# A change to a kernel

A Trainium2 kernel in raw Bass for eight cores. Each change is traced through the code before it is run; then its result is given, and at the end why.

## The inputs

The reference program's inputs, by name, type and shape, before any split over the cores:

~~~text
L0_attn_x: float32 [8, 2048, 2048]
L0_attn_Wi: float32 [128, 2048]
L0_attn_Wo: float32 [2048, 128]
L0_attn_A_log: float32 [128, 16]
L0_attn_Wb: float32 [16, 128]
L0_attn_Wc: float32 [16, 128]
L0_attn_Wdt: float32 [128, 128]
L0_attn_b_dt: float32 [128]
L0_attn_Wg: float32 [128, 2048]
L0_ffn_w_norm: float32 [2048]
L0_ffn_w_gv: float32 [16384, 2048]
L0_ffn_w_out: float32 [2048, 8192]
~~~

## The kernel

This version passes the check below. Parts that the changes do not touch are left out, as marked.

~~~python
import contextlib
import numpy as np
import concourse.bass as bass
import concourse.mybir as mybir
from concourse.bass_utils import run_bass_kernel_spmd
F32 = mybir.dt.float32
BF16 = mybir.dt.bfloat16
FP8 = mybir.dt.float8e4
FP16 = mybir.dt.float16
ALU = mybir.AluOpType
AF = mybir.ActivationFunctionType
AX = mybir.AxisListType
S = 2048
D = 2048
NSC = 128
KST = 16
H = 8192
TS = 512
NTS = S // TS
DC = D // 128
HC = H // 128
NT = S // 128
HALF = S // 2
EPS = 1e-5
QB = 127.0
MAGIC = 12582912.0
RING = 5
class Queue:
    def __init__(self, stack, nc, name):
        self.h = stack.enter_context(nc.semaphore(name))
        self.n = 0
        self.items = []
        self.seen = {}
    def wait(self, *tokens):
        for tok in tokens:
            if tok is None:
                continue
            h, v = tok
            if self.seen.get(id(h), 0) >= v:
                continue
            self.seen[id(h)] = v
            self.items.append((None, h, v))
    def do(self, fn, count=True):
        if count:
            self.n += 1
        self.items.append((fn, self.h if count else None, 1))
        return (self.h, self.n)
    def dma(self, slot, fn):
        slot.n += 16
        self.items.append((fn, slot.h, 16))
        return (slot.h, slot.n)
    def emit(self, eng):
        for fn, h, v in self.items:
            if fn is None:
                eng.wait_ge(h, v)
            else:
                r = fn(eng)
                if h is not None:
                    r.then_inc(h, v)
class Slot:
    def __init__(self, stack, nc, name):
        self.h = stack.enter_context(nc.semaphore(name))
        self.n = 0
def build_program():
    nc = bass.Bass("TRN2", target_bir_lowering=False)
    st = contextlib.ExitStack()
    def din(name, shape):
        return nc.dram_tensor(name, shape, F32, kind="ExternalInput").ap()
    xq = din("xq", [NTS, 4, 128, 4 * TS])
    xn = din("xn", [NT, 128, D])
# ... lines 71 to 81 left out
    out = nc.dram_tensor("out", [NT, 128, D], F32, kind="ExternalOutput").ap()
    u_sp = nc.dram_tensor("u_sp", [NT, HC // 2, 128, 256], F32, kind="Internal").ap()
    y_sp = nc.dram_tensor("y_sp", [NSC, S], F32, kind="Internal").ap()
    wo_sp = nc.dram_tensor("wo_sp", [NSC, D], BF16, kind="Internal").ap()
    qo_sp = nc.dram_tensor("qo_sp", [HC, 128, D // 2], BF16, kind="Internal").ap()
    pe = Queue(st, nc, "sPE")
    dv = Queue(st, nc, "sDVE")
    ac = Queue(st, nc, "sACT")
    po = Queue(st, nc, "sPOOL")
    sp = Queue(st, nc, "sSP")
    def slot(name):
        return Slot(st, nc, name)
    def sb(stack, name, shape, dt, side="left"):
        return stack.enter_context(nc.sbuf_tensor(name, shape, dt, side=side))
    def ps(stack, name, shape, dt=F32):
        return stack.enter_context(nc.psum_tensor(name, shape, dt))
# ... lines 98 to 102 left out
    epsc = sb(st, "epsc", [128, 1], F32)
    nega = sb(st, "nega", [NSC, KST], F32)
# ... lines 105 to 113 left out
    SUM, SSQ, MU, MU2, VAR, SD, RS, V1, V2, SD2, RI, GM, HM, RH, SR, SUMB = range(16)
    def col(kind, i, n=1):
        return st1[:, kind * NT + i:kind * NT + i + n]
    sQ = contextlib.ExitStack()
    q1 = sb(sQ, "q1", [128, NTS * DC * TS], FP16)
    NHALF = 5
# ... lines 120 to 126 left out
    NFRONT = 2 + 16 + 1 + 2 * HC - 2
    rcount = [-NFRONT % RING]
    def ring_load(src):
        s = rcount[0] % RING
        rcount[0] += 1
        ap = rap[s]
        sp.wait(*rfree[s])
        tok = sp.dma(rslot[s], lambda e: e.dma_start(out=ap, in_=src))
        rfree[s] = []
        return s, ap, tok
    one = [slot(f"ld{i}") for i in range(4)]
    sA = contextlib.ExitStack()
    sB = contextlib.ExitStack()
    wo_s = sb(sA, "wo_s", [NSC, D], BF16)
    wi_s = sb(sB, "wi_s", [128, DC * NSC], BF16, "right")
    wg_s = sb(sB, "wg_s", [128, DC * NSC], BF16, "right")
    wdt_s = sb(sB, "wdt_s", [NSC, NSC], BF16, "right")
    wdt_f = sb(sB, "wdt_f", [NSC, NSC], F32, "right")
    wbc_f = sb(sB, "wbc_f", [NSC, 2 * KST], F32, "right")
    wbc_b = sb(sB, "wbc_b", [NSC, 2 * KST], BF16, "right")
    alog_s = sb(sB, "alog_s", [NSC, KST], F32, "right")
    carry = sb(sB, "carry", [NSC, KST], F32, "right")
    zbf = sb(sB, "zbf", [NSC, 2 * TS], BF16, "right")
    gsil = sb(sB, "gsil", [NSC, 2 * TS], F32, "right")
    dt_s = sb(sB, "dt_s", [NSC, 2 * TS], F32, "right")
    w_s = sb(sB, "w_s", [NSC, 2 * TS], F32, "right")
    sp2 = sb(sB, "sp2", [NSC, TS], F32, "right")
    ak = sb(sB, "ak", [NSC, 2 * TS], F32, "right")
    uk = sb(sB, "uk", [NSC, 2 * TS], F32, "right")
    stk = sb(sB, "stk", [NSC, 2 * TS], F32, "right")
    pk = sb(sB, "pk", [NSC, 2 * TS], F32, "right")
    yf = sb(sB, "yf", [NSC, TS], F32, "right")
    ybf = sb(sA, "ybf", [NSC, 2 * TS], BF16)
    NX = 3
    res = sb(sA, "res", [128, NX * D], F32)
    qb = sb(sA, "qb", [128, 2 * D], BF16)
    wnb = sb(sA, "wnb", [128, D], F32)
    pA = contextlib.ExitStack()
    pz = ps(pA, "pz", [NSC, TS])
    pg = ps(pA, "pg", [NSC, TS])
    pb = ps(pA, "pb", [NSC, TS])
    pc = ps(pA, "pc", [NSC, TS])
    py = ps(pA, "py", [NSC, TS])
    pwo = ps(pA, "pwo", [128, 2 * TS])
    ptr = ps(pA, "ptr", [128, D // 2], BF16)
    xslot = [slot(f"xn{i}") for i in range(NX)]
    def chain(*fns):
        for f in fns:
            t = dv.do(f)
            dv.wait(t)
        return t
    t_small = None
    for ap, src in ((wdt_f[:], wdtT), (wbc_f[:, 0:KST], wbT), (wbc_f[:, KST:2 * KST], wcT),
                    (alog_s[:], alog), (bdt_s[:], bdt)):
        t_small = po.dma(one[0], lambda e, ap=ap, src=src: e.dma_start(out=ap, in_=src))
    t_wn = po.dma(one[1], lambda e: e.dma_start(out=wnb[:], in_=wnrep))
    t_one = po.do(lambda e: e.memset(onesf[:], 1.0))
    po.wait(t_one)
    t_idf = po.do(lambda e: e.affine_select(out=identf[:], in_=onesf[:], pattern=[[-1, 128]],
                                            compare_op=ALU.is_equal, fill=0.0, base=0,
                                            channel_multiplier=1))
    po.wait(t_idf)
    t_idb = po.do(lambda e: e.tensor_copy(out=identb[:], in_=identf[:]))
    t_magp = dv.do(lambda e: e.memset(magp[:], MAGIC))
    t_mag = dv.do(lambda e: e.memset(magn[:], -MAGIC))
    t_eps = dv.do(lambda e: e.memset(epsc[:], EPS))
    t_car = dv.do(lambda e: e.memset(carry[:], 0.0))
    def cast_in(src, out):
        s, ap, tok = ring_load(src)
        dv.wait(tok)
        t = dv.do(lambda e: e.tensor_copy(out=out, in_=ap))
        rfree[s].append(t)
        return t
    g_tiles = [(j, h) for j in range(2, HC) for h in (1, 0)] + [(0, 0), (1, 0), (0, 1), (1, 1)]
    g_next = [0]
    w_tok = {}
    t_absd, t_absa = [None], [None]
    def abs_act(n=1):
        for _ in range(n):
            i = g_next[0]
            if i >= len(g_tiles) - 2:
                return
            g_next[0] += 1
            s, ap, tok = ring_load(wgvt[g_tiles[i]])
            ac.wait(tok)
            t_absa[0] = ac.do(lambda e, ap=ap, i=i: e.activation(out=ap, in_=ap, func=AF.Abs,
                                                     accum_out=accg[:, i:i + 1]))
            rfree[s].append(t_absa[0])
    def abs_dve(n=1, keep=False):
        for _ in range(n):
            i = g_next[0]
            if i >= len(g_tiles) - (0 if keep else 2):
                return
            g_next[0] += 1
            s, ap, tok = ring_load(wgvt[g_tiles[i]])
            dv.wait(tok)
            t_absd[0] = dv.do(lambda e, ap=ap, i=i: e.tensor_reduce(
                out=accg[:, i:i + 1], in_=ap, axis=AX.X, op=ALU.add, apply_absolute_value=True))
            if keep:
                w_tok[g_tiles[i]] = (s, ap, tok)
            else:
                rfree[s].append(t_absd[0])
    t_cast, t_zg, t_zb, t_gs, t_dtm, t_dt, t_w, t_sp = {}, {}, {}, {}, {}, {}, {}, {}
    def half(buf, q):
        return buf[:, (q % 2) * TS:(q % 2 + 1) * TS]
    xbf = q1[:].bitcast(BF16)
    def xq_cast(q, c):
        o = xbf[:, (q * DC + 4 * c) * TS:(q * DC + 4 * c + 4) * TS]
        t_cast[(q, c)] = cast_in(xq[q, c], o)
    def zg_mm(q, c):
        pe.wait(t_cast[(q, c)], t_wib, t_wgb)
        if c == 0:
            pe.wait(t_w.get(q - 1), t_dt.get(q - 1))
        for k in range(4 * c, 4 * c + 4):
            for dst, w in ((pz, wi_s), (pg, wg_s)):
                t_zg[q] = pe.do(lambda e, dst=dst, w=w, k=k: e.matmul(
                    dst[:], w[:, k * NSC:(k + 1) * NSC],
                    xbf[:, (q * DC + k) * TS:(q * DC + k + 1) * TS],
                    start=(k == 0), stop=(k == DC - 1)), count=(k == DC - 1))
    def zg_out(q):
        ac.wait(t_zg[q], t_pcl.get(q - 2))
        t_zb[q] = ac.do(lambda e: e.copy(out=half(zbf, q), in_=pz[:]))
        ac.wait(t_ybf.get(q - 2))
        t_gs[q] = ac.do(lambda e: e.activation(out=half(gsil, q), in_=pg[:], func=AF.Silu))
        pe.wait(t_zb[q], t_gs[q], t_wdtb)
        t_dtm[q] = pe.do(lambda e: e.matmul(pg[:], wdt_s[:], half(zbf, q), start=True, stop=True))
    def softplus(q):
        d = half(dt_s, q)
        ac.wait(t_dtm[q], t_small, t_akl.get(q - 2))
        ac.do(lambda e: e.activation(out=d, in_=pg[:], func=AF.Relu, bias=bdt_s[:]))
        ac.wait(t_dt.get(q - 1))
        t = ac.do(lambda e: e.activation(out=sp2[:], in_=pg[:], func=AF.Abs, bias=bdt_s[:]))
        ac.wait(t)
        t = ac.do(lambda e: e.activation(out=sp2[:], in_=sp2[:], func=AF.Exp, scale=-1.0))
        if q == 0:
            t_na0 = ac.do(lambda e: e.activation(out=nega[:], in_=alog_s[:], func=AF.Exp))
            dv.wait(t_na0)
            t_na[0] = dv.do(lambda e: e.tensor_scalar_mul(out=nega[:], in0=nega[:], scalar1=-1.0))
        ac.wait(t)
        t_sp[q] = ac.do(lambda e: e.activation(out=sp2[:], in_=sp2[:], func=AF.Ln, bias=1.0))
    def dt_w(q):
        d = half(dt_s, q)
        dv.wait(t_sp[q])
        t_dt[q] = dv.do(lambda e: e.tensor_add(out=d, in0=d, in1=sp2[:]))
        dv.wait(t_dt[q], t_uk.get(16 * q - 17))
        t_w[q] = dv.do(lambda e: e.tensor_mul(out=half(w_s, q), in0=d, in1=pz[:]))
    NSTEP = 4 * KST
    t_ak, t_uk, t_st, t_p, t_pb, t_pc, t_y = {}, {}, {}, {}, {}, {}, {}
    t_na, t_ybf, t_yf, t_pcl, t_akl, t_cy, t_ysp = [None], {}, {}, {}, {}, {}, {}
    def emit_ak(t):
        q, k = divmod(t, KST)
        ac.wait(t_na[0], t_dt[q], t_st.get(t - 2))
        t_ak[t] = ac.do(lambda e: e.activation(out=half(ak, t), in_=half(dt_s, q),
                                               func=AF.Identity, scale=nega[:, k:k + 1],
                                               bias=1.0))
        if k == KST - 1:
            t_akl[q] = t_ak[t]
    def emit_bc(t, dst, c, kept, after):
        q, k = divmod(t, KST)
        pe.wait(t_wbc, t_zb[q], after)
        kept[t] = pe.do(lambda e: e.matmul(
            dst[:], wbc_b[:, c + k:c + k + 1].broadcast_to((NSC, 128)), half(zbf, q),
            start=True, stop=True))
        if k == KST - 1 and c:
            t_pcl[q] = kept[t]
    def emit_uk(t):
        q = t // KST
        dv.wait(t_pb[t], t_w[q])
        t_uk[t] = dv.do(lambda e: e.tensor_mul(out=half(uk, t), in0=half(w_s, q), in1=pb[:]))
    def scan_dve(t):
        q, k = divmod(t, KST)
        dv.wait(t_ak[t], t_uk[t], t_cy.get(t - KST), t_car)
        t_st[t] = dv.do(lambda e: e.tensor_tensor_scan(
            out=half(stk, t), data0=half(ak, t), data1=half(uk, t),
            initial=carry[:, k:k + 1], op0=ALU.mult, op1=ALU.add))
        if t + 1 < NSTEP:
            emit_uk(t + 1)
        dv.wait(t_st[t], t_pc[t], t_y.get(t - 2))
        t_p[t] = dv.do(lambda e: e.tensor_mul(out=half(pk, t), in0=half(stk, t), in1=pc[:]))
        t_cy[t] = dv.do(lambda e: e.tensor_copy(out=carry[:, k:k + 1],
                                                in_=half(stk, t)[:, TS - 1:TS]))
    def scan_pe(t):
        q, k = divmod(t, KST)
        if t + 2 < NSTEP:
            emit_bc(t + 2, pb, 0, t_pb, t_uk[t + 1])
        if t + 1 < NSTEP:
            emit_bc(t + 1, pc, KST, t_pc, t_p[t])
        pe.wait(t_p[t], t_idf)
        if k == 0:
            pe.wait(t_ybf.get(q - 1))
        t_y[t] = pe.do(lambda e: e.matmul(py[:], identf[:], half(pk, t), start=(k == 0),
                                          stop=(k == KST - 1)))
    def y_out(q):
        dv.wait(t_y[16 * q + 15], t_gs[q], t_ysp.get(q - 1))
        t_yf[q] = dv.do(lambda e: e.tensor_mul(out=yf[:], in0=py[:], in1=half(gsil, q)))
        dv.wait(t_yf[q], t_wol.get(q - 2))
        t_ybf[q] = dv.do(lambda e: e.tensor_copy(out=half(ybf, q), in_=yf[:]))
        po.wait(t_yf[q])
        t_ysp[q] = po.dma(one[2], lambda e: e.dma_start(
            out=y_sp[:, q * TS:(q + 1) * TS], in_=yf[:]))
    t_rt = {}
    t_xn, t_s1, t_sq, t_g, t_gm, t_t, t_qb, t_tr, t_ev, t_wol = {}, {}, {}, {}, {}, {}, {}, {}, {}, {}
    def rs(i):
        return res[:, (i % NX) * D:(i % NX + 1) * D]
    def qbi(i):
        return qb[:, (i % 2) * D:(i % 2 + 1) * D]
    def xload(i):
        if i < NT:
            po.wait(t_qb.get(i - NX))
            t_xn[i] = po.dma(xslot[i % NX], lambda e: e.dma_start(out=rs(i), in_=xn[i]))
    def wo_mm(i, h):
        q = i // 4
        pe.wait(t_ybf[q], t_wob, t_s1.get((i, 0) if h else (i - 1, 1)))
        for c in range(2):
            t_wol[(i, h)] = pe.do(lambda e, c=c: e.matmul(
                pwo[:, c * TS:(c + 1) * TS], half(ybf, q)[:, (i % 4) * 128:(i % 4 + 1) * 128],
                wo_s[:, (2 * h + c) * TS:(2 * h + c + 1) * TS], start=True, stop=True),
                count=(c == 1))
        if i % 4 == 3 and h == 1:
            t_wol[q] = t_wol[(i, h)]
    def add_res(i, h):
        r = rs(i)[:, h * 1024:(h + 1) * 1024]
        dv.wait(t_wol[(i, h)], t_xn[i])
        t_s1[(i, h)] = dv.do(lambda e: e.scalar_tensor_tensor(
            out=r, in0=pwo[:], scalar=1.0, in1=r, op0=ALU.mult, op1=ALU.add,
            accum_out=col(SUMB if h else SUM, i)))
    def square(i):
        ac.wait(t_s1[(i, 0)], t_s1[(i, 1)], t_tr.get((i - 2, 1)), t_qb.get(i - 2))
        t_sq[i] = ac.do(lambda e: e.activation(out=qbi(i), in_=rs(i), func=AF.Square,
                                               accum_out=col(SSQ, i)))
    def root(i0, dst, src):
        c = lambda k: col(k, i0, 2)
        ac.wait((dv.h, dv.n), t_eps)
        return ac.do(lambda e: e.activation(out=c(dst), in_=c(src), func=AF.Sqrt, bias=epsc[:]))
    def stats(i0):
        c = lambda k: col(k, i0, 2)
        dv.wait(t_sq[i0], t_sq[i0 + 1])
        chain(lambda e: e.tensor_add(out=c(SUM), in0=c(SUM), in1=c(SUMB)),
              lambda e: e.tensor_scalar_mul(out=c(MU), in0=c(SUM), scalar1=1.0 / D),
              lambda e: e.tensor_mul(out=c(MU2), in0=c(MU), in1=c(MU)),
              lambda e: e.scalar_tensor_tensor(out=c(VAR), in0=c(SSQ), scalar=1.0 / D,
                                               in1=c(MU2), op0=ALU.mult, op1=ALU.subtract))
        t_rt[(i0, 0)] = root(i0, SD, VAR)
    def stats2(i0):
        c = lambda k: col(k, i0, 2)
        dv.wait(t_rt[(i0, 0)])
        chain(lambda e: e.reciprocal(out=c(RS), in_=c(SD)),
              lambda e: e.tensor_mul(out=c(V1), in0=c(VAR), in1=c(RS)),
              lambda e: e.tensor_mul(out=c(V2), in0=c(V1), in1=c(RS)))
        t_rt[(i0, 1)] = root(i0, SD2, V2)
    def g_of(i):
        dv.wait(t_wn)
        t_g[i] = dv.do(lambda e: e.scalar_tensor_tensor(
            out=rs(i), in0=rs(i), scalar=col(MU, i), in1=wnb[:], op0=ALU.subtract, op1=ALU.mult))
        dv.wait(t_g[i])
        t_gm[i] = dv.do(lambda e: e.tensor_reduce(
            out=col(GM, i), in_=rs(i), axis=AX.X, op=ALU.max, apply_absolute_value=True))
    def scales(i0):
        c = lambda k: col(k, i0, 2)
        dv.wait(t_gm[i0 + 1], t_rt[(i0, 1)])
        chain(lambda e: e.reciprocal(out=c(RI), in_=c(SD2)),
              lambda e: e.tensor_mul(out=c(RI), in0=c(RI), in1=c(RS)),
              lambda e: e.tensor_mul(out=c(HM), in0=c(GM), in1=c(RI)),
              lambda e: e.tensor_scalar_max(out=hcl[:, i0:i0 + 2], in0=c(HM), scalar1=EPS),
              lambda e: e.reciprocal(out=c(RH), in_=hcl[:, i0:i0 + 2]),
              lambda e: e.scalar_tensor_tensor(out=c(SR), in0=c(RH), scalar=QB, in1=c(RI),
                                               op0=ALU.mult, op1=ALU.mult))
    def round_dve(i):
        t_t[i] = dv.do(lambda e: e.tensor_scalar(
            out=rs(i), in0=rs(i), scalar1=col(SR, i), scalar2=MAGIC, op0=ALU.mult, op1=ALU.add))
    def round_act(i):
        ac.wait(t_t[i], t_mag, t_tr.get((i - 2, 1)), t_sq[i])
        t_qb[i] = ac.do(lambda e: e.activation(out=qbi(i), in_=rs(i), func=AF.Identity,
                                               bias=magn[:]))
    def trans(i, h):
        pe.wait(t_qb[i], t_idb, t_ev.get((i, 0) if h else (i - 1, 1)))
        for k in range(8):
            t_tr[(i, h)] = pe.do(lambda e, k=k: e.transpose(
                ptr[:, k * 128:(k + 1) * 128],
                qbi(i)[:, (8 * h + k) * 128:(8 * h + k + 1) * 128], identb[:]), count=(k == 7))
    def trans_out(i, h):
        ts, c0 = i // 4, (i % 4) * 128
        o = q1[:, (ts * DC + 8 * h) * TS:(ts * DC + 8 * h + 8) * TS].rearrange(
            "p (k w) -> p k w", k=8)[:, :, c0:c0 + 128]
        ac.wait(t_tr[(i, h)])
        t_ev[(i, h)] = ac.do(lambda e: e.copy(out=o, in_=ptr.ap().rearrange("p (k w) -> p k w",
                                                                            k=8)))
    def tiles(t):
        if t >= 16 and t < 16 + NT * 4:
            g, s = divmod(t - 16, 8)
            a, b = 2 * g, 2 * g + 1
            if s == 0:
                add_res(a, 0)
                wo_mm(a, 1)
            elif s == 1:
                add_res(a, 1)
                wo_mm(b, 0)
                square(a)
            elif s == 2:
                add_res(b, 0)
                wo_mm(b, 1)
            elif s == 3:
                add_res(b, 1)
                square(b)
            elif s == 4:
                stats(a)
                g_of(a)
            elif s == 5:
                stats2(a)
                g_of(b)
            elif s == 6:
                scales(a)
                round_dve(a)
                round_act(a)
                xload(a + NX)
                trans(a, 0)
            elif s == 7:
                round_dve(b)
                round_act(b)
                xload(b + NX)
                trans_out(a, 0)
                trans(a, 1)
                if b + 1 < NT and (b + 1) % 4:
                    wo_mm(b + 1, 0)
        if t >= 24 and (t - 24) % 8 < 3 and (t - 24) // 8 < NT // 2:
            g, s = divmod(t - 24, 8)
            a, b = 2 * g, 2 * g + 1
            if s == 0:
                trans_out(a, 1)
                trans(b, 0)
            elif s == 1:
                trans_out(b, 0)
                trans(b, 1)
            else:
                trans_out(b, 1)
    t_T = {}
    def bsums(p, T):
        B = lambda kh, q: q1[:, ((2 * p + q) * DC + 8 * kh) * TS:
                             ((2 * p + q) * DC + 8 * kh + 8) * TS]
        T1, T2, T3 = (T[:, i * 8 * TS:(i + 1) * 8 * TS] for i in range(3))
        T4 = B(0, 1)
        dv.wait(t_ev[(8 * p + 7, 1)])
        sub = lambda o, x, y: dv.do(lambda e: e.tensor_tensor(out=o, in0=x, in1=y,
                                                              op=ALU.subtract))
        t_T[(p, 3)] = sub(T3, B(1, 1), B(0, 1))
        t_T[(p, 1)] = sub(T1, B(0, 1), B(0, 0))
        dv.wait(t_T[(p, 1)])
        t_T[(p, 2)] = sub(T2, B(1, 1), T1)
        dv.wait(t_T[(p, 2)])
        t_T[(p, 4)] = sub(T4, B(1, 0), T2)
        return {"B11": B(0, 0), "B21": B(1, 0), "B22": B(1, 1), "T1": T1, "T2": T2, "T3": T3,
                "T4": T4}
    for i in range(NX):
        t_xn[i] = None
    t_wib = cast_in(wiT, wi_s[:])
    t_wgb = cast_in(wgT, wg_s[:])
    dv.wait(t_small)
    t_wdtb = dv.do(lambda e: e.tensor_copy(out=wdt_s[:], in_=wdt_f[:]))
# ... lines 485 to 490 left out
    t_wob = cast_in(woT, wo_s[:])
    po.wait(t_wob)
    po.dma(one[2], lambda e: e.dma_start(out=wo_sp, in_=wo_s[:]))
    zg_out(0)
    softplus(0)
    abs_act(2)
    dt_w(0)
    emit_ak(0)
    emit_ak(1)
    emit_bc(0, pb, 0, t_pb, None)
    emit_bc(0, pc, KST, t_pc, None)
    emit_uk(0)
    emit_bc(1, pb, 0, t_pb, t_uk[0])
    for t in range(NSTEP + 16 + 3):
        q, k = divmod(t, KST)
        if t < NSTEP:
            scan_dve(t)
            scan_pe(t)
            if q + 1 < 4:
                if k in (1, 3, 5, 7):
                    xq_cast(q + 1, (k - 1) // 2)
                elif k in (2, 4, 6, 8):
                    zg_mm(q + 1, (k - 2) // 2)
                elif k == 10:
                    zg_out(q + 1)
                elif k == 11:
                    softplus(q + 1)
                elif k == 13:
                    dt_w(q + 1)
        tiles(t)
        if t < NSTEP:
            if k == KST - 1:
                y_out(q)
                wo_mm(4 * q, 0)
            if t + 2 < NSTEP:
                emit_ak(t + 2)
            abs_act(2 if t % 4 == 3 else 1)
            if t % 4 == 1:
                abs_dve(1)
        else:
            abs_act(1)
            abs_dve(1)
        if t == NSTEP + 4:
            dv.wait((ac.h, ac.n), (pe.h, pe.n), (dv.h, dv.n), t_ysp[3])
            sB.close()
            Ta = sb(sQ, "Ta", [128, 3 * 8 * TS], FP16, "right")
            Bop = [bsums(0, Ta), None]
    c1b = sb(sQ, "c1b", [128, S], F32, "right")
    dg = sb(sA, "dg", [128, 2 * TS], F32)
    t_c1, t_cm = [None] * NTS, [None] * NTS
    for b in range(NTS):
        o = dg[:, (b % 2) * TS:(b % 2 + 1) * TS]
        dv.wait(t_cm[b - 2] if b >= 2 else None, (dv.h, dv.n), t_idf)
        for i in range(4):
            t = dv.do(lambda e, o=o, i=i, b=b: e.tensor_scalar(
                out=o[:, i * 128:(i + 1) * 128], in0=identf[:],
                scalar1=hcl[:, 4 * b + i:4 * b + i + 1], scalar2=None, op0=ALU.mult))
        abs_dve(1)
        bank_ = (pb, pc)[b % 2]
        pe.wait(t, t_one, t_c1[b - 2] if b >= 2 else t_uk[NSTEP - 1], t_p[NSTEP - 1])
        t_cm[b] = pe.do(lambda e, o=o, bank_=bank_: e.matmul(bank_[:], onesf[:], o, start=True,
                                                             stop=True))
        abs_act(1)
        ac.wait(t_cm[b])
        t_c1[b] = ac.do(lambda e, b=b, bank_=bank_: e.copy(out=c1b[:, b * TS:(b + 1) * TS],
                                                           in_=bank_[:]))
    abs_act(200)
    abs_dve(2, keep=True)
    dv.wait(t_absa[0], t_absd[0])
    t = dv.do(lambda e: e.tensor_reduce(out=red2[:, 0:1], in_=accg[:], axis=AX.X, op=ALU.add))
    pe.wait(t, t_one, t_s1[(NT - 1, 1)])
    t = pe.do(lambda e: e.matmul(pwo[:, 0:1], onesf[:], red2[:, 0:1], start=True, stop=True))
    dv.wait(t)
    t_mg = chain(lambda e: e.tensor_scalar(out=wsc[:, 0:1], in0=pwo[:, 0:1],
                                           scalar1=1.0 / (2 * H * D), scalar2=EPS,
                                           op0=ALU.mult, op1=ALU.max))
    t_sgv = chain(lambda e: e.reciprocal(out=wsc[:, 1:2], in_=wsc[:, 0:1]))
    t_mq = chain(lambda e: e.tensor_scalar_mul(out=wsc[:, 2:3], in0=wsc[:, 0:1], scalar1=1.0 / QB),
                 lambda e: e.tensor_scalar(out=c1c[:], in0=hcl[:], scalar1=wsc[:, 2:3],
                                           scalar2=None, op0=ALU.mult))
    t_pend = [t_ev[(NT - 1, 1)], t_mq, (pe.h, pe.n), (ac.h, ac.n), t_ysp[3]]
    pA.close()
    sA.close()
    sR.close()
    sF = contextlib.ExitStack()
    Tb = sb(sQ, "Tb", [128, 3 * 8 * TS], FP16, "right")
    Mx = sb(sF, "Mx", [128, S], F32)
    NW = 3
    wop = sb(sF, "wop", [128, NW * 7 * 1024], FP8)
    wa21 = sb(sF, "wa21", [128, 1024], FP8)
    sn = sb(sF, "sn", [128, 4 * TS], F32)
    sg = sb(sF, "sg", [128, 4 * TS], F32)
    NU = 3
    ub = sb(sF, "ub", [128, NU * 2 * TS], F32)
    NO = 4
    qo_t = sb(sF, "qo_t", [128, NO * 1024], FP8)
    pF = contextlib.ExitStack()
    pvg = ps(pF, "pvg", [128, 8 * TS])
    uslot = [slot(f"us{i}") for i in range(NU)]
# ... lines 590 to 592 left out
    hcount = [4]
    def half_load(src):
        s = hcount[0] % NHALF
        hcount[0] += 1
        ap = ring[:, s * 1024:(s + 1) * 1024]
        sp.wait(*hfree[s])
        tok = sp.dma(hslot[s], lambda e: e.dma_start(out=ap, in_=src))
        hfree[s] = []
        return s, ap, tok
    for eng in (dv, pe, ac, po):
        eng.wait(*t_pend)
    AOP = {"A11": 0, "A12": 1, "A22": 2, "S1": 3, "S2": 4, "S3": 5, "S4": 6}
    GATE, VAL = 1, 0
    t_A, t_setend = {}, {}
    def wset(jp, h):
        return (2 * jp + (0 if h == GATE else 1)) % NW
    def aop(jp, h, name):
        c = (wset(jp, h) * 7 + AOP[name]) * 1024
        return wop[:, c:c + 1024]
    def wsrc(jp, h, i):
        return wgvt[2 * jp + i // 2, h][:, (i % 2) * 1024:(i % 2 + 1) * 1024]
    def before(jp, h):
        return t_setend.get((jp - 2, VAL) if h == GATE else (jp - 1, GATE))
    def tern_half(jp, h, i, src=None, eng=None):
        s, ap, tok = src or half_load(wsrc(jp, h, i))
        eng = eng or po
        eng.wait(tok, t_mq)
        t = eng.do(lambda e: e.tensor_scalar(out=ap, in0=ap, scalar1=wsc[:, 1:2], scalar2=MAGIC,
                                             op0=ALU.mult, op1=ALU.add))
        out = aop(jp, h, ("A11", "A12", None, "A22")[i]) if i != 2 else wa21[:]
        ac.wait(t, t_as.get("A21") if i == 2 else None, before(jp, h))
        t_A[(jp, h, i)] = ac.do(lambda e: e.activation(out=out, in_=ap, func=AF.Sign,
                                                       bias=magn[:], saturate=False))
        hfree[s].append(t_A[(jp, h, i)])
    t_as = {}
    def wsums(jp, h):
        A = lambda n: aop(jp, h, n)
        def tt(o, x, y, op):
            t_as[(jp, h, o)] = dv.do(lambda e: e.tensor_tensor(out=A(o), in0=x, in1=y, op=op,
                                                                    saturate=False))
            return t_as[(jp, h, o)]
        dv.wait(before(jp, h), *(t_A[(jp, h, i)] for i in range(4)))
        tt("S3", A("A11"), wa21[:], ALU.subtract)
        t = tt("S1", wa21[:], A("A22"), ALU.add)
        t_as["A21"] = t
        dv.wait(t)
        t = tt("S2", A("S1"), A("A11"), ALU.subtract)
        dv.wait(t)
        tt("S4", A("A12"), A("S2"), ALU.subtract)
    o_abs, t_qo, t_os = {}, {}, {}
    def osrc(i):
        return woutT[i // 2][:, (i % 2) * 1024:(i % 2 + 1) * 1024]
    def abs_half(i):
        s, ap, tok = half_load(osrc(i))
        ac.wait(tok)
        o_abs[i] = ac.do(lambda e: e.activation(out=ap, in_=ap, func=AF.Abs,
                                                accum_out=acco[:, i:i + 1]))
        hfree[s].append(o_abs[i])
    def tern_o(i):
        s, ap, tok = half_load(osrc(i))
        ac.wait(tok, t_so[0], t_magp)
        t = ac.do(lambda e: e.activation(out=ap, in_=ap, func=AF.Identity, scale=wsc[:, 4:5],
                                         bias=magp[:]))
        if i >= 1:
            store_o(i - 1)
        ac.wait(t, t_os.get(i - NO))
        t_qo[i] = ac.do(lambda e: e.activation(out=qo_t[:, (i % NO) * 1024:(i % NO + 1) * 1024],
                                               in_=ap, func=AF.Sign, bias=magn[:],
                                               saturate=False))
        hfree[s].append(t_qo[i])
    def store_o(i):
        ac.wait(t_qo[i])
        t_os[i] = ac.dma(oslot[i % NO], lambda e: e.dma_start(
            out=qo_sp[i // 2][:, (i % 2) * 512:(i % 2 + 1) * 512],
            in_=qo_t[:, (i % NO) * 1024:(i % NO + 1) * 1024].bitcast(BF16)))
    t_so = [None]
    def mean_o(bank):
        dv.wait(o_abs[2 * HC - 1])
        t = dv.do(lambda e: e.tensor_reduce(out=red2[:, 1:2], in_=acco[:], axis=AX.X, op=ALU.add))
        pe.wait(t)
# ... lines 673 to 682 left out
    PB, PD, PC, PA = range(4)
    CH = (("P1", PA, "A11", "B11", True), ("P7", PD, "S3", "T3", True),
# ... lines 685 to 687 left out
    A_TOK = {"A11": 0, "A12": 1, "A22": 3}
    t_pr, t_sn, t_x, t_y, t_e, t_u, t_us, t_ua, t_mxx = {}, {}, {}, {}, {}, {}, {}, {}, {}
    def bank(h, b):
        c = ((0 if h == GATE else 4) + b) * TS
        return pvg[:, c:c + TS]
    def products(n, xs):
        jp, tp, h = n // 4, (n // 2) % 2, 1 - n % 2
        for x in xs:
            name, b, a, t2, first = CH[x]
            if b == PA:
                pe.wait({"P1": t_y.get(n - 2), "P6": t_sn.get((n, "p1")),
                         "P5": t_sn.get((n, "u2"))}[name])
                if name == "P1":
                    pe.wait(t_sn.get((n - 2, "u4")), t_rd_o[0])
            elif b == PD:
                pe.wait(t_red.get(0) if n == NSET - 1 else None)
                pe.wait(t_x.get(n - 2) if first else t_sn[(n, "p7")])
            else:
                pe.wait((t_x if b == PB else t_y).get(n - 2))
            pe.wait(t_A[(jp, h, A_TOK[a])] if a in A_TOK else t_as[(jp, h, a)])
            pe.wait(t_T[(tp, int(t2[1]))] if t2[0] == "T" else None)
            w, m, o = aop(jp, h, a), Bop[tp][t2], bank(h, b)
            for k in range(8):
# ... lines 711 to 718 left out
    SN = {"p1": (0, "P1", PA), "u2": (1, "P6", PA), "u4": (2, "P5", PA), "p7": (3, "P7", PD)}
    def snap(n, name):
        h = 1 - n % 2
        i, prod, b = SN[name]
        ac.wait(t_pr[(n, prod)], (t_x if i < 2 else t_y).get(n - 1))
        t_sn[(n, name)] = ac.do(lambda e: e.copy(out=sn[:, i * TS:(i + 1) * TS], in_=bank(h, b)))
    def parts(n, v):
        h, tp = 1 - n % 2, (n // 2) % 2
        c = ((0 if h == GATE else 4) + 2 * v) * TS
        m = 2 * (n // 2) + v
        return (h, pvg[:, c:c + 2 * TS], sn[:, 2 * v * TS:(2 * v + 2) * TS],
                sg[:, 2 * v * TS:(2 * v + 2) * TS],
                ub[:, (m % NU) * 2 * TS:(m % NU + 1) * 2 * TS], m, 2 * tp + v)
# ... lines 732 to 757 left out
    def through(n, v):
        h, p, snv, sgv, uv, m, q = parts(n, v)
        if h == GATE:
            ac.wait(t_e[(n, v)])
            t_e[(n, v)] = ac.do(lambda e: e.activation(out=sgv, in_=sgv, func=AF.Silu))
        else:
            jp = n // 4
            ac.wait(t_u[m])
            t_us[m] = ac.dma(uslot[m % NU], lambda e: e.dma_start(
                out=u_sp[4 * q:4 * q + 4, jp].rearrange("t p w -> p t w"),
                in_=uv.rearrange("p (t w) -> p t w", t=4)))
            t_ua[m] = ac.do(lambda e: e.activation(out=sgv, in_=uv, func=AF.Abs))
    def largest(n, v):
        h, p, snv, sgv, uv, m, q = parts(n, v)
        o = Mx[:, q * TS:(q + 1) * TS].rearrange("p (t w) -> p t w", t=4)
        a = sgv.rearrange("p (t j w) -> p j t w", j=2, t=4)
        dv.wait(t_ua[m], t_mx0, t_mxx.get((n - 4, v)))
        t = dv.do(lambda e: e.tensor_max(out=o, in0=a[:, 0], in1=o))
        dv.wait(t)
        t_mxx[(n, v)] = dv.do(lambda e: e.tensor_max(out=o, in0=a[:, 1], in1=o))
# ... lines 778 to 791 left out
    def stage_max(g, h):
        pe.wait(*(t_mxx[(n, v)] for n in (NSET - 3 + 2 * g,) for v in (0, 1)),
                t_x[NSET - 3 + 2 * g], t_y[NSET - 3 + 2 * g])
        for i in range(8):
            t_tr2[g] = pe.do(lambda e, i=i: e.transpose(
                bank2(h, 0)[:, i * 128:(i + 1) * 128],
                Mx[:, (8 * g + i) * 128:(8 * g + i + 1) * 128], identf[:]), count=(i == 7))
        dv.wait(t_tr2[g])
        t_red[g] = dv.do(lambda e: e.tensor_reduce(
            out=hcl[:, 8 * g:8 * g + 8].rearrange("p (t w) -> p t w", w=1),
            in_=bank2(h, 0).rearrange("p (t w) -> p t w", t=8), axis=AX.X, op=ALU.max))
    def bank2(h, b):
        c = ((0 if h == GATE else 4) + b) * TS
        return pvg[:, c:c + 2 * TS]
# ... lines 806 to 822 left out
    def stage_diags(g):
        dv.wait(t_sc[g], t_rows.get(0), t_pr[(NSET - 3, "P5")])
        for k, ap in enumerate((hcl, col(HM, 0, NT))):
            for i in range(8):
                t_dgs[(g, k)] = dv.do(lambda e, i=i, k=k, ap=ap: e.tensor_scalar(
                    out=dg2[:, (8 * k + i) * 128:(8 * k + i + 1) * 128], in0=identf[:],
                    scalar1=ap[:, 8 * g + i:8 * g + i + 1], scalar2=None, op0=ALU.mult))
    def stage_rows(g, h):
        for k in (0, 1):
            pe.wait(t_dgs[(g, k)], t_red[g], t_x[NSET - 2 + g], t_y[NSET - 2 + g])
            o = bank2(h, 2 - 2 * k)
            for b in range(2):
# ... lines 835 to 846 left out
    def first_loads():
        for f in hfree:
            sp.wait(*f)
        sp.wait(t_pr[(NSET - 3, "P5")], *(t_os[i] for i in range(2 * HC - NO, 2 * HC)))
        t_y0[0] = sp.dma(one[3], lambda e: e.dma_start(out=ta32[:, 0:S], in_=y_sp))
        t_y0[0] = sp.dma(one[3], lambda e: e.dma_start(out=wo2, in_=wo_sp))
        for b in range(4):
            load_qo(b)
    def load_u(i, c):
        m = 8 * i + c
        if m == 0:
            sp.wait(*(t_us[k] for k in range(NSET - 2 - NU, NSET - 2)))
        sp.wait(t_q2.get(m - 3))
        t_ust[m] = sp.dma(stslot[m % 3], lambda e: e.dma_start(
            out=ring[:, (m % 3) * 1024:(m % 3 + 1) * 1024].rearrange("p (j w) -> p j w", j=4),
            in_=u_sp[i, 4 * c:4 * c + 4].rearrange("j p w -> p j w")))
    def load_qo(b):
        if b == 4:
            sp.wait(t_pr[(NSET - 1, "P5")])
        o = (qoa if b < 8 else qob)[:, b % 8 * 4 * D:(b % 8 + 1) * 4 * D]
        t_qo_in[b] = sp.dma(qslot[b], lambda e: e.dma_start(
            out=o.bitcast(BF16).rearrange("p (j w) -> p j w", j=4),
            in_=qo_sp[4 * b:4 * b + 4].rearrange("j p w -> p j w")))
    def quant(i, c):
        m = 8 * i + c
        uc = ring[:, (m % 3) * 1024:(m % 3 + 1) * 1024]
        u3 = uc.rearrange("p (j w) -> p j w", j=8)
        sc = s2b[:, i * 128:(i + 1) * 128].rearrange("p (j w) -> p j w", j=1).broadcast_to(
            (128, 8, 128))
        dv.wait(t_ust[m], t_s2b[i // 8])
        t = dv.do(lambda e: e.tensor_tensor(out=u3, in0=u3, in1=sc, op=ALU.mult))
        dv.wait(t, t_mm2.get(i - 2), t_pr[(NSET - (3 if m < 4 else 1), "P5")])
        t_q2[m] = dv.do(lambda e: e.tensor_scalar(
            out=q2c[(i % 2) * 8 + c], in0=uc, scalar1=MAGIC, scalar2=-MAGIC, op0=ALU.add,
            op1=ALU.add))
    def po_(i):
        return pvg[:, (i % 2) * D:(i % 2 + 1) * D]
    def lt(i):
        return ta32[:, (i % 2) * D:(i % 2 + 1) * D]
    def mm2_begin(i):
        pe.wait(t_rd.get(i - 2), t_yr[i // 8], t_s2b[i // 8], t_y0[0],
                t_yr.get(1), t_s2b.get(1))
        for b in range(4):
            pe.do(lambda e, b=b: e.matmul(
                po_(i)[:, b * TS:(b + 1) * TS], yr[:, i * 128:(i + 1) * 128],
                wo2[:, b * TS:(b + 1) * TS], start=True, stop=False), count=False)
# ... lines 893 to 905 left out
    def load_ln(i):
        sp.wait(t_out.get(i - 2), t_yr[1])
        t = sp.dma(ltslot[i % 2], lambda e: e.dma_start(out=lt(i), in_=xn[i]))
        ac.wait(t)
        t_lnt[i] = ac.do(lambda e: e.activation(out=lt(i), in_=lt(i), func=AF.Identity,
                                                scale=col(V1, i), bias=col(V2, i)))
    def finish(i):
# ... lines 913 to 926 left out
        ac.wait(t)
        t = ac.do(lambda e: e.activation(out=c(SD), in_=c(VAR), func=AF.Sqrt, bias=epsc[:]))
        dv.wait(t)
        chain(lambda e: e.reciprocal(out=c(RS), in_=c(SD)))
        t = dv.do(lambda e: e.tensor_scalar(out=lt(i), in0=lt(i), scalar1=c(MU), scalar2=c(RS),
                                            op0=ALU.subtract, op1=ALU.mult))
        po.wait(t)
        t_out[i] = po.dma(otslot[i % 2], lambda e: e.dma_start(out=out[i], in_=lt(i)))
    for i in (0, 2, 1, 3):
        s, ap, tok = w_tok[(i // 2, GATE)]
        tern_half(0, GATE, i, (2 * s + i % 2, ap[:, (i % 2) * 1024:(i % 2 + 1) * 1024], tok),
                  dv if i % 2 == 0 else po)
    t_mx0 = po.do(lambda e: e.memset(Mx[:], 0.0))
    wsums(0, GATE)
    for i in range(4):
        tern_half(0, VAL, i)
    NSET = 2 * HC
    n_o = [0, 0]
    def job(n, i):
        jp, s = divmod(n, 4)
        if s in (0, 2) or jp == HC // 2 - 1:
            if jp < HC // 4:
                abs_half(n_o[0])
                n_o[0] += 1
            elif n_o[1] < 2 * HC:
                tern_o(n_o[1])
                n_o[1] += 1
        elif jp + 1 < HC // 2:
            tern_half(jp + 1, GATE if s == 1 else VAL, i)
    for n in range(NSET):
        jp, s = divmod(n, 4)
        products(n, [0])
        if n >= 1:
            combine(n - 1, 1)
        if s == 0:
            wsums(jp, VAL)
        elif s == 3 and jp + 1 < HC // 2:
            wsums(jp + 1, GATE)
        if n == NSET - 1:
            stage_diags(0)
        if n == 0:
            Bop[1] = bsums(1, Tb)
        snap(n, "p1")
        if n >= 1:
            through(n - 1, 0)
        products(n, [2] if n == 0 else [1])
        if n:
            snap(n, "p7")
# ... lines 975 to 1044 left out
    for i in range(NT):
# ... lines 1046 to 1054 left out
        finish(i)
    sp.wait(t_out[NT - 1], t_out[NT - 2])
    s2.close()
    pF.close()
# ... lines 1059 to 1067 left out
def kernel(L0_attn_x, L0_attn_Wi, L0_attn_Wo, L0_attn_A_log, L0_attn_Wb,
# ... lines 1069 to 1073 left out
    B = x.shape[0]
# ... lines 1075 to 1092 left out
    res = run_bass_kernel_spmd(nc, in_maps, core_ids=list(range(B)))
# ... lines 1094 to 1098 left out
~~~

## The check

Each version is built for the chip and then run in the instruction-level simulator with its race detector on. The run must end, and the outputs must be finite and agree with the reference within bounds. A version can fail by a data race, a semaphore race, a deadlock, NaN or inf, wrong values, a read of memory that it has not written, or a refusal by the build. The simulator fills memory that was never written with NaN and refuses most reads of bytes that still belong to an earlier tile. The race detector takes semaphore waits and drains, with what follows from them, as order. Queue order serves between TensorE's matmuls and transposes, except in the row-tile case below; on another engine it does not order a compute instruction's write after an earlier compute instruction's read, whatever the distance. It also counts as data races, when nothing orders them, two engines on one PSUM bank and 32-partition quadrant, reads included; two matmuls from different row tiles of one tiling mode into one bank and quadrant; and two Pool instructions in which different Q7 cores both read or both write the same 16 partitions, the cores being counted from each operand's start partition. A wait on an engine's compute instruction covers its earlier compute instructions. Most reads of SBUF or PSUM bytes last written under another tensor's name are refused, padding included.

## Change 1, to the kernel above

~~~diff
--- before.py
+++ after.py
@@ -151,7 +151,7 @@
     dt_s = sb(sB, "dt_s", [NSC, 2 * TS], F32, "right")
     w_s = sb(sB, "w_s", [NSC, 2 * TS], F32, "right")
     sp2 = sb(sB, "sp2", [NSC, TS], F32, "right")
-    ak = sb(sB, "ak", [NSC, 2 * TS], F32, "right")
+    ak = sb(sB, "ak", [NSC, 3 * TS], F32, "right")
     uk = sb(sB, "uk", [NSC, 2 * TS], F32, "right")
     stk = sb(sB, "stk", [NSC, 2 * TS], F32, "right")
     pk = sb(sB, "pk", [NSC, 2 * TS], F32, "right")
@@ -160,6 +160,7 @@
     NX = 3
     res = sb(sA, "res", [128, NX * D], F32)
     qb = sb(sA, "qb", [128, 2 * D], BF16)
+    sqj = sb(sA, "sqj", [128, D], BF16)
     wnb = sb(sA, "wnb", [128, D], F32)
     pA = contextlib.ExitStack()
     pz = ps(pA, "pz", [NSC, TS])
@@ -191,10 +192,10 @@
     t_mag = dv.do(lambda e: e.memset(magn[:], -MAGIC))
     t_eps = dv.do(lambda e: e.memset(epsc[:], EPS))
     t_car = dv.do(lambda e: e.memset(carry[:], 0.0))
-    def cast_in(src, out):
+    def cast_in(src, out, eng=dv):
         s, ap, tok = ring_load(src)
-        dv.wait(tok)
-        t = dv.do(lambda e: e.tensor_copy(out=out, in_=ap))
+        eng.wait(tok)
+        t = eng.do(lambda e: e.tensor_copy(out=out, in_=ap))
         rfree[s].append(t)
         return t
     g_tiles = [(j, h) for j in range(2, HC) for h in (1, 0)] + [(0, 0), (1, 0), (0, 1), (1, 1)]
@@ -232,7 +233,7 @@
     xbf = q1[:].bitcast(BF16)
     def xq_cast(q, c):
         o = xbf[:, (q * DC + 4 * c) * TS:(q * DC + 4 * c + 4) * TS]
-        t_cast[(q, c)] = cast_in(xq[q, c], o)
+        t_cast[(q, c)] = cast_in(xq[q, c], o, po if q else dv)
     def zg_mm(q, c):
         pe.wait(t_cast[(q, c)], t_wib, t_wgb)
         if c == 0:
@@ -273,12 +274,14 @@
     NSTEP = 4 * KST
     t_ak, t_uk, t_st, t_p, t_pb, t_pc, t_y = {}, {}, {}, {}, {}, {}, {}
     t_na, t_ybf, t_yf, t_pcl, t_akl, t_cy, t_ysp = [None], {}, {}, {}, {}, {}, {}
+    def akb(t):
+        return ak[:, (t % 3) * TS:(t % 3 + 1) * TS]
     def emit_ak(t):
         q, k = divmod(t, KST)
-        ac.wait(t_na[0], t_dt[q], t_st.get(t - 2))
-        t_ak[t] = ac.do(lambda e: e.activation(out=half(ak, t), in_=half(dt_s, q),
-                                               func=AF.Identity, scale=nega[:, k:k + 1],
-                                               bias=1.0))
+        po.wait(t_na[0], t_dt[q], t_st.get(t - 3))
+        t_ak[t] = po.do(lambda e: e.tensor_scalar(out=akb(t), in0=half(dt_s, q),
+                                                  scalar1=nega[:, k:k + 1], scalar2=1.0,
+                                                  op0=ALU.mult, op1=ALU.add))
         if k == KST - 1:
             t_akl[q] = t_ak[t]
     def emit_bc(t, dst, c, kept, after):
@@ -297,7 +300,7 @@
         q, k = divmod(t, KST)
         dv.wait(t_ak[t], t_uk[t], t_cy.get(t - KST), t_car)
         t_st[t] = dv.do(lambda e: e.tensor_tensor_scan(
-            out=half(stk, t), data0=half(ak, t), data1=half(uk, t),
+            out=half(stk, t), data0=akb(t), data1=half(uk, t),
             initial=carry[:, k:k + 1], op0=ALU.mult, op1=ALU.add))
         if t + 1 < NSTEP:
             emit_uk(t + 1)
@@ -324,7 +327,7 @@
         po.wait(t_yf[q])
         t_ysp[q] = po.dma(one[2], lambda e: e.dma_start(
             out=y_sp[:, q * TS:(q + 1) * TS], in_=yf[:]))
-    t_rt = {}
+    t_rt, t_stat, t_scl = {}, {}, {}
     t_xn, t_s1, t_sq, t_g, t_gm, t_t, t_qb, t_tr, t_ev, t_wol = {}, {}, {}, {}, {}, {}, {}, {}, {}, {}
     def rs(i):
         return res[:, (i % NX) * D:(i % NX + 1) * D]
@@ -332,8 +335,8 @@
         return qb[:, (i % 2) * D:(i % 2 + 1) * D]
     def xload(i):
         if i < NT:
-            po.wait(t_qb.get(i - NX))
-            t_xn[i] = po.dma(xslot[i % NX], lambda e: e.dma_start(out=rs(i), in_=xn[i]))
+            ac.wait(t_qb.get(i - NX))
+            t_xn[i] = ac.dma(xslot[i % NX], lambda e: e.dma_start(out=rs(i), in_=xn[i]))
     def wo_mm(i, h):
         q = i // 4
         pe.wait(t_ybf[q], t_wob, t_s1.get((i, 0) if h else (i - 1, 1)))
@@ -351,29 +354,32 @@
             out=r, in0=pwo[:], scalar=1.0, in1=r, op0=ALU.mult, op1=ALU.add,
             accum_out=col(SUMB if h else SUM, i)))
     def square(i):
-        ac.wait(t_s1[(i, 0)], t_s1[(i, 1)], t_tr.get((i - 2, 1)), t_qb.get(i - 2))
-        t_sq[i] = ac.do(lambda e: e.activation(out=qbi(i), in_=rs(i), func=AF.Square,
+        ac.wait(t_s1[(i, 0)], t_s1[(i, 1)], t_sq.get(i - 1))
+        t_sq[i] = ac.do(lambda e: e.activation(out=sqj[:], in_=rs(i), func=AF.Square,
                                                accum_out=col(SSQ, i)))
-    def root(i0, dst, src):
+    def root(i0, k, dst, src):
+        c = lambda kind: col(kind, i0, 2)
+        ac.wait(t_stat[(i0, k)], t_eps)
+        t_rt[(i0, k)] = ac.do(lambda e: e.activation(out=c(dst), in_=c(src), func=AF.Sqrt,
+                                                     bias=epsc[:]))
+    def mean(i0):
         c = lambda k: col(k, i0, 2)
-        ac.wait((dv.h, dv.n), t_eps)
-        return ac.do(lambda e: e.activation(out=c(dst), in_=c(src), func=AF.Sqrt, bias=epsc[:]))
+        dv.wait(t_s1[(i0 + 1, 1)])
+        chain(lambda e: e.tensor_add(out=c(SUM), in0=c(SUM), in1=c(SUMB)),
+              lambda e: e.tensor_scalar_mul(out=c(MU), in0=c(SUM), scalar1=1.0 / D),
+              lambda e: e.tensor_mul(out=c(MU2), in0=c(MU), in1=c(MU)))
     def stats(i0):
         c = lambda k: col(k, i0, 2)
         dv.wait(t_sq[i0], t_sq[i0 + 1])
-        chain(lambda e: e.tensor_add(out=c(SUM), in0=c(SUM), in1=c(SUMB)),
-              lambda e: e.tensor_scalar_mul(out=c(MU), in0=c(SUM), scalar1=1.0 / D),
-              lambda e: e.tensor_mul(out=c(MU2), in0=c(MU), in1=c(MU)),
-              lambda e: e.scalar_tensor_tensor(out=c(VAR), in0=c(SSQ), scalar=1.0 / D,
-                                               in1=c(MU2), op0=ALU.mult, op1=ALU.subtract))
-        t_rt[(i0, 0)] = root(i0, SD, VAR)
+        t_stat[(i0, 0)] = dv.do(lambda e: e.scalar_tensor_tensor(
+            out=c(VAR), in0=c(SSQ), scalar=1.0 / D, in1=c(MU2), op0=ALU.mult, op1=ALU.subtract))
     def stats2(i0):
         c = lambda k: col(k, i0, 2)
         dv.wait(t_rt[(i0, 0)])
-        chain(lambda e: e.reciprocal(out=c(RS), in_=c(SD)),
-              lambda e: e.tensor_mul(out=c(V1), in0=c(VAR), in1=c(RS)),
-              lambda e: e.tensor_mul(out=c(V2), in0=c(V1), in1=c(RS)))
-        t_rt[(i0, 1)] = root(i0, SD2, V2)
+        t_stat[(i0, 1)] = chain(
+            lambda e: e.reciprocal(out=c(RS), in_=c(SD)),
+            lambda e: e.tensor_mul(out=c(V1), in0=c(VAR), in1=c(RS)),
+            lambda e: e.tensor_mul(out=c(V2), in0=c(V1), in1=c(RS)))
     def g_of(i):
         dv.wait(t_wn)
         t_g[i] = dv.do(lambda e: e.scalar_tensor_tensor(
@@ -384,7 +390,7 @@
     def scales(i0):
         c = lambda k: col(k, i0, 2)
         dv.wait(t_gm[i0 + 1], t_rt[(i0, 1)])
-        chain(lambda e: e.reciprocal(out=c(RI), in_=c(SD2)),
+        t_scl[i0] = chain(lambda e: e.reciprocal(out=c(RI), in_=c(SD2)),
               lambda e: e.tensor_mul(out=c(RI), in0=c(RI), in1=c(RS)),
               lambda e: e.tensor_mul(out=c(HM), in0=c(GM), in1=c(RI)),
               lambda e: e.tensor_scalar_max(out=hcl[:, i0:i0 + 2], in0=c(HM), scalar1=EPS),
@@ -395,7 +401,7 @@
         t_t[i] = dv.do(lambda e: e.tensor_scalar(
             out=rs(i), in0=rs(i), scalar1=col(SR, i), scalar2=MAGIC, op0=ALU.mult, op1=ALU.add))
     def round_act(i):
-        ac.wait(t_t[i], t_mag, t_tr.get((i - 2, 1)), t_sq[i])
+        ac.wait(t_t[i], t_mag, t_tr.get((i - 2, 1)))
         t_qb[i] = ac.do(lambda e: e.activation(out=qbi(i), in_=rs(i), func=AF.Identity,
                                                bias=magn[:]))
     def trans(i, h):
@@ -421,44 +427,49 @@
             elif s == 1:
                 add_res(a, 1)
                 wo_mm(b, 0)
+            elif s == 2:
                 square(a)
-            elif s == 2:
                 add_res(b, 0)
                 wo_mm(b, 1)
             elif s == 3:
                 add_res(b, 1)
+                mean(a)
+            elif s == 4:
                 square(b)
-            elif s == 4:
-                stats(a)
                 g_of(a)
             elif s == 5:
-                stats2(a)
+                stats(a)
                 g_of(b)
             elif s == 6:
+                stats2(a)
+            elif s == 7:
                 scales(a)
                 round_dve(a)
+                if b + 1 < NT and (b + 1) % 4:
+                    wo_mm(b + 1, 0)
+        if t >= 24 and (t - 24) % 8 < 6 and (t - 24) // 8 < NT // 2:
+            g, s = divmod(t - 24, 8)
+            a, b = 2 * g, 2 * g + 1
+            order = [(a, 0), (a, 1), (b, 0), (b, 1)]
+            if s == 0:
                 round_act(a)
                 xload(a + NX)
-                trans(a, 0)
-            elif s == 7:
                 round_dve(b)
+            elif s == 1:
                 round_act(b)
                 xload(b + NX)
-                trans_out(a, 0)
-                trans(a, 1)
-                if b + 1 < NT and (b + 1) % 4:
-                    wo_mm(b + 1, 0)
-        if t >= 24 and (t - 24) % 8 < 3 and (t - 24) // 8 < NT // 2:
-            g, s = divmod(t - 24, 8)
-            a, b = 2 * g, 2 * g + 1
-            if s == 0:
-                trans_out(a, 1)
-                trans(b, 0)
-            elif s == 1:
-                trans_out(b, 0)
-                trans(b, 1)
+                trans(a, 0)
             else:
-                trans_out(b, 1)
+                trans_out(*order[s - 2])
+                if s < 5:
+                    trans(*order[s - 1])
+    def roots(t):
+        if t >= 16 and t < 16 + NT * 4 and (t - 16) % 8 >= 6:
+            a = (t - 16) // 8 * 2
+            if (t - 16) % 8 == 6:
+                root(a, 0, SD, VAR)
+            else:
+                root(a, 1, SD2, V2)
     t_T = {}
     def bsums(p, T):
         B = lambda kh, q: q1[:, ((2 * p + q) * DC + 8 * kh) * TS:
@@ -469,11 +480,19 @@
         sub = lambda o, x, y: dv.do(lambda e: e.tensor_tensor(out=o, in0=x, in1=y,
                                                               op=ALU.subtract))
         t_T[(p, 3)] = sub(T3, B(1, 1), B(0, 1))
+        yield
         t_T[(p, 1)] = sub(T1, B(0, 1), B(0, 0))
+        yield
         dv.wait(t_T[(p, 1)])
         t_T[(p, 2)] = sub(T2, B(1, 1), T1)
         dv.wait(t_T[(p, 2)])
+        yield
         t_T[(p, 4)] = sub(T4, B(1, 0), T2)
+    def bops(p, T):
+        B = lambda kh, q: q1[:, ((2 * p + q) * DC + 8 * kh) * TS:
+                             ((2 * p + q) * DC + 8 * kh + 8) * TS]
+        T1, T2, T3 = (T[:, i * 8 * TS:(i + 1) * 8 * TS] for i in range(3))
+        T4 = B(0, 1)
         return {"B11": B(0, 0), "B21": B(1, 0), "B22": B(1, 1), "T1": T1, "T2": T2, "T3": T3,
                 "T4": T4}
     for i in range(NX):
@@ -501,7 +520,8 @@
     emit_bc(0, pc, KST, t_pc, None)
     emit_uk(0)
     emit_bc(1, pb, 0, t_pb, t_uk[0])
-    for t in range(NSTEP + 16 + 3):
+    tsum = None
+    for t in range(NSTEP + 16 + 6):
         q, k = divmod(t, KST)
         if t < NSTEP:
             scan_dve(t)
@@ -517,26 +537,33 @@
                     softplus(q + 1)
                 elif k == 13:
                     dt_w(q + 1)
+        if t + 2 < NSTEP:
+            emit_ak(t + 2)
+        roots(t)
+        abs_act(2 if t < NSTEP and t % 4 == 3 else 1)
         tiles(t)
         if t < NSTEP:
             if k == KST - 1:
                 y_out(q)
                 wo_mm(4 * q, 0)
-            if t + 2 < NSTEP:
-                emit_ak(t + 2)
-            abs_act(2 if t % 4 == 3 else 1)
-            if t % 4 == 1:
-                abs_dve(1)
-        else:
-            abs_act(1)
+        elif t >= NSTEP + 8:
             abs_dve(1)
-        if t == NSTEP + 4:
-            dv.wait((ac.h, ac.n), (pe.h, pe.n), (dv.h, dv.n), t_ysp[3])
+        if t == NSTEP + 3:
+            dv.wait(t_ak[NSTEP - 1], t_y[NSTEP - 1], t_pc[NSTEP - 1], t_ysp[3], (dv.h, dv.n))
             sB.close()
             Ta = sb(sQ, "Ta", [128, 3 * 8 * TS], FP16, "right")
-            Bop = [bsums(0, Ta), None]
+            Bop = [bops(0, Ta), None]
+            tsum = bsums(0, Ta)
+        if tsum and t % 2 == 0:
+            next(tsum, None)
     c1b = sb(sQ, "c1b", [128, S], F32, "right")
+    dv.wait(t_ev[(NT - 1, 1)], t_qb[NT - 1], t_s1[(NT - 1, 1)], t_wol[3])
+    sA.close()
+    Tb = sb(sQ, "Tb", [128, 3 * 8 * TS], FP16, "right")
+    sA = contextlib.ExitStack()
     dg = sb(sA, "dg", [128, 2 * TS], F32)
+    tsum = bsums(1, Tb)
+    Bop[1] = bops(1, Tb)
     t_c1, t_cm = [None] * NTS, [None] * NTS
     for b in range(NTS):
         o = dg[:, (b % 2) * TS:(b % 2 + 1) * TS]
@@ -546,6 +573,7 @@
                 out=o[:, i * 128:(i + 1) * 128], in0=identf[:],
                 scalar1=hcl[:, 4 * b + i:4 * b + i + 1], scalar2=None, op0=ALU.mult))
         abs_dve(1)
+        next(tsum, None)
         bank_ = (pb, pc)[b % 2]
         pe.wait(t, t_one, t_c1[b - 2] if b >= 2 else t_uk[NSTEP - 1], t_p[NSTEP - 1])
         t_cm[b] = pe.do(lambda e, o=o, bank_=bank_: e.matmul(bank_[:], onesf[:], o, start=True,
@@ -554,7 +582,9 @@
         ac.wait(t_cm[b])
         t_c1[b] = ac.do(lambda e, b=b, bank_=bank_: e.copy(out=c1b[:, b * TS:(b + 1) * TS],
                                                            in_=bank_[:]))
-    abs_act(200)
+    for _ in range(2 * HC):
+        abs_act(1)
+        abs_dve(1)
     abs_dve(2, keep=True)
     dv.wait(t_absa[0], t_absd[0])
     t = dv.do(lambda e: e.tensor_reduce(out=red2[:, 0:1], in_=accg[:], axis=AX.X, op=ALU.add))
@@ -573,7 +603,6 @@
     sA.close()
     sR.close()
     sF = contextlib.ExitStack()
-    Tb = sb(sQ, "Tb", [128, 3 * 8 * TS], FP16, "right")
     Mx = sb(sF, "Mx", [128, S], F32)
     NW = 3
     wop = sb(sF, "wop", [128, NW * 7 * 1024], FP8)
@@ -936,10 +965,10 @@
         s, ap, tok = w_tok[(i // 2, GATE)]
         tern_half(0, GATE, i, (2 * s + i % 2, ap[:, (i % 2) * 1024:(i % 2 + 1) * 1024], tok),
                   dv if i % 2 == 0 else po)
-    t_mx0 = po.do(lambda e: e.memset(Mx[:], 0.0))
     wsums(0, GATE)
     for i in range(4):
         tern_half(0, VAL, i)
+    t_mx0 = po.do(lambda e: e.memset(Mx[:], 0.0))
     NSET = 2 * HC
     n_o = [0, 0]
     def job(n, i):
@@ -964,8 +993,6 @@
             wsums(jp + 1, GATE)
         if n == NSET - 1:
             stage_diags(0)
-        if n == 0:
-            Bop[1] = bsums(1, Tb)
         snap(n, "p1")
         if n >= 1:
             through(n - 1, 0)
~~~

### Trace

**Step 1. The hunks, in order.**
- `ak` grows from two to three halves (+2048 bytes, right side). New `sqj` is [128, D] BF16 (+4096 bytes, in `sA`).
- `cast_in` takes an engine. `xq_cast` for q ≥ 1 runs on Pool.
- `emit_ak` moves from ACT to a Pool `tensor_scalar` on `akb(t)`, waiting `t_st.get(t - 3)`. The scan reads `akb(t)`.
- `xload` is issued from ACT. `square` writes `sqj` and waits `t_sq.get(i - 1)`.
- `root` is split out and called by `roots(t)`. `mean` is split from `stats`. `t_stat` is new; `t_scl` is set but unread.
- `round_act` drops its `t_sq[i]` wait. The `tiles` schedule is restaged, with its second branch now six steps long.
- `bsums` becomes a generator and `bops` returns the operands. The loop ends at `NSTEP + 22`, and `sB` closes at `NSTEP + 3`.
- `sA` closes early, `Tb` is allocated then, and `dg` goes into a fresh `sA`.
- The abs loop is interleaved. The `Mx` memset moves later, and the second `bsums` call at n = 0 goes away.

**Step 2. `ak` on Pool.**
Three slots: t = 0, 1, 2 use slots 0, 1, 2. `emit_ak(3)`, issued in trip 1, waits `t_st[0]`; the last, `emit_ak(63)` in trip 61, waits `t_st[60]`. Each covers the scan that read the slot. The reader waits `t_ak[t]`.

Does the overwrite of `dt_s` still wait for Pool? `softplus` waits `t_akl.get(q - 2)`, which is now a Pool token. Operands are SBUF with a [P,1] scalar, and no PSUM is touched, so the Trainium skill's ban on GpSimd in PSUM is kept.

**Step 3. Casts on Pool.**
`eng.wait(tok)` precedes the copy and `rfree[s].append(t)` carries the Pool token to the next load. `zg_mm` waits `t_cast[(q, c)]`. `q1` is overwritten by `trans_out` for group 1 from t = 42, while `zg_mm(1, ·)` is at t ≤ 8. PE's later transposes, waited as `t_tr`, cover those reads. Closed.

**Step 4. `xload` from ACT.**
It waits `t_qb.get(i - NX)`, the last reader of that `res` slot. For g = 0, `xload(3)` is in trip 24 and `add_res(3, 0)` in trip 26. `xload(4)` is in trip 25 and its use in trip 32. The previous DMA on the slot's semaphore was consumed by `add_res`, so its increments are finished. Closed.

**Step 5. Statistics order.**
For g = 0:
- t = 18: `square(0)`
- t = 19: `mean(0)`
- t = 20: `square(1)`, `g_of(0)`
- t = 21: `stats(0)`, `g_of(1)`
- t = 22: `root(0, 0, …)` then `stats2(0)`
- t = 23: `root(0, 1, …)` then `scales(0)`, `round_dve(0)`

`t_stat` and `t_rt` exist at each use. The last group uses t = 72..79 and its second branch t = 80..85, inside `range(86)`. `mean` waits `t_s1[(i0 + 1, 1)]`, and `MU` is complete before `g_of`.

**Step 6. Does `g_of(a)` still wait for the square that reads the same row?**
`square` reads `in_=rs(i)` on ACT. `g_of` writes `out=rs(i)` on DVE after only `dv.wait(t_wn)`. Formerly `stats(a)` stood directly before `g_of(a)` with `dv.wait(t_sq[i0], t_sq[i0 + 1])`. Now `stats(a)` comes one trip after `g_of(a)`. The row `g_of(b)` is still behind it; `g_of(a)` is not.

**Step 7. Is there an indirect order for g = 0?**
`square(0)` is in trip 18, `g_of(0)` in trip 20. DVE waits issued between them:
- `add_res(1, ·)`: `t_wol` (PE) and `t_xn[1]`, an initial load. `t_s1` is DVE's own.
- `scan_dve(19)` and `scan_dve(20)`: `t_ak[19]`, `t_ak[20]` (Pool), `t_uk`, `t_cy`, `t_st`, `t_pb`, `t_pc`, `t_y`.

The latest PE work these reach is `scan_pe(19)` and the `wo_mm` calls. Their waits are DVE tokens, `t_zb[1]`, constants and old casts. No PE wait in those trips names an ACT instruction after `square(0)`: `zg_out` is at k = 10, and the first `trans` is in trip 25.

Pool: `t_ak[20]` is issued in trip 18, after the cast of trip 17. The cast load of trip 19 recycles the fifth earlier load. Counting back gives trip 18 abs, trip 17 abs, trip 17 cast, trip 16 abs, trip 15 abs, all before `square(0)`. `abs_dve` does not run until t ≥ 72. No path exists.

**Step 8. Later groups.**
For g = 1, `square(2)` is in trip 26, followed on ACT by `trans_out(0, 0)`. `trans(0, 1)` waits that `t_ev`, and `scan_dve(28)` waits `t_pc[28]`, later on PE. That orders `g_of(2)` in trip 28. Step 7's gap is therefore in the first group, where no transpose exists yet. The Trainium skill says engines run independently and synchronise only through semaphores, so the two trips between give no order.

**Step 9. Transposes and `qb`.**
`square` no longer writes `qb`, and `round_act` waits `t_tr.get((i - 2, 1))`. `sqj` rewrites wait `t_sq.get(i - 1)`. The order runs `trans(a,0)`, out, `trans(a,1)`, …, each `trans` behind the preceding `t_ev`. Closed.

**Step 10. `Ta`, `Tb`, `dg`.**
`Ta` is 24576 bytes. Before its first write, DVE waits the last `ak`, `py` and `pc` tokens, `t_ysp[3]` and itself. The four subtractions land at t = 68, 70, 72, 74, and `Tb`'s in the four `b` trips. In-place `T4` follows `dv.wait(t_T[(p, 2)])`. `dg` falls on old `wo_s`: `t_wol[3]` covers the matmuls and the waited `one[2]` total covers its store.

Space: `sB` plus `sA`, `q1` and a ring assumed at 40960 bytes come to 203840 bytes before small tensors. The unchanged `sF` phase needs 206848 by the same count if 20480 of ring remain. The allocation of the ring is left out, so this is only an indication.

**Step 11. Abs loop and `Mx`.**
The loops stop at `len(g_tiles) - 2`, and `keep=True` takes the last two. `largest` waits `t_mx0`. Every token waited on was made earlier in program order, so no cycle forms.

**Step 12. Weighing.**
One fault stands: the DVE write of `rs(0)` by `g_of(0)` is unordered with ACT's read of it in `square(0)`. The detector judges order from waits, so it should report this on every schedule, even when timing keeps the values right. The forecast is a data race at the first tile group.

Verdict before the run: it fails with a data race (chance of passing: 4 in 100).

### Result

The version failed with a data race.

~~~text
RaceCondition: Single-core race (core 0)
WRITE(res) without proper synchronization with prior op READ(res) which is Activation instruction #42, but this WRITE is only synchronized with Activation instructions through #35.
Prior Instruction I-17818 : ACT Activation out=[dt.bfloat16@sqj_set:[[2048, 128], [1, 2048]], dt.float32@st1_set+16:[[256, 128], [1, 1]]] in=[dt.float32@res_set:[[6144, 128], [1, 2048]], 0, 1, 0] func=ActivationFunctionType.Square  update:S[sACT]++1
Current Instruction I-13385 : DVE TensorScalarPtr out=[dt.float32@res_set:[[6144, 128], [1, 2048]]] in=[dt.float32@res_set:[[6144, 128], [1, 2048]], dt.float32@st1_set+32:[[256, 128], [1, 1]], dt.float32@wnb_set:[[2048, 128], [1, 2048]]] op0=AluOpType.subtract reverse0=False op1=AluOpType.mult reverse1=False apply_transpose=False is_tensor_scalar_addr=False is_scalar_tensor_tensor=True is_tensor_tensor_scan=False negate_second_output=False  update:S[sDVE]++1
~~~

## Trying a fix

Step 6 found it. The WRITE(res) is DVE `g_of(0)`; the READ(res) is `square(0)`, Activation #42, while DVE is synchronized only through #35. `g_of` must wait for `t_sq[i]`: there the wait serves every row and leaves the restaged `stats` alone.

~~~diff
--- before.py
+++ after.py
@@ -382,5 +382,5 @@
             lambda e: e.tensor_mul(out=c(V2), in0=c(V1), in1=c(RS)))
     def g_of(i):
-        dv.wait(t_wn)
+        dv.wait(t_wn, t_sq[i])
         t_g[i] = dv.do(lambda e: e.scalar_tensor_tensor(
             out=rs(i), in0=rs(i), scalar=col(MU, i), in1=wnb[:], op0=ALU.subtract, op1=ALU.mult))
~~~

`t_sq[a]` is made at s == 2, two trips before `g_of(a)`, and `square(a)` waits only for earlier `add_res` and `square` tokens, so the read is ordered and no cycle forms. For `g_of(b)`, `stats(a)` already waits the same token. No space or semaphore count changes. The remaining risk is a second race hidden by this one, in the early `Ta` and `Tb` allocation or in left-out lines; the printed waits there appear complete. Chance of passing: 88 in 100.

The patched version passed the check.

The pass confirms that the patch cures the fault and that no other race, refusal or wrong value shows in this check; the patched version was not run on a chip. The wait adds only the missing order, and for `g_of(b)` it is skipped as already seen. It gives up only the freedom of `g_of(a)` to overlap `square(a)`. The forecast's leftover doubts about `Ta`, `Tb` and left-out lines did not come true here.

## Why change 1 failed

The rule, from the check's text and the message, is that a write needs a wait path to an earlier read on another engine. Before the change `stats(a)`, directly in front of `g_of(a)`, carried that wait. A chip is exposed too: the Trainium skill's architecture page says engines synchronise only through semaphores and calls unsynced access to one memory a real hazard. A late square would sum overwritten values into `SSQ`.

The trace in hindsight. The forecast was right. Step 6 decided it and step 7 showed that no indirect path exists in the first group. Step 8 is false in "Step 7's gap is therefore in the first group": groups 6 and 7 have it as well. `square(12)` is in trip 66 and `g_of(12)` in trip 68, after the scans have ended. `add_res(13, 1)` waits for `wo_mm(13, 1)`, issued before `trans(10, 1)`. `square(14)` (trip 74) and `g_of(14)` (trip 76) are alike: `abs_dve` of trip 75 reaches back only to ACT's abs of trip 73. These two are derived, not run; the patched wait names `t_sq[i]` for each tile and so covers them. Step 10's space sum rested on an assumed ring size; the patched version's pass settles the space and `Tb` doubts under this check.

To carry over. When a step is moved later in a software pipeline, list the waits it carried and check each access that used to follow it and relied on them, in the first groups and in the tail where the scan's waits are absent.
